# A change to a kernel

A Trainium2 kernel in raw Bass. Each change is traced through the code before it is run; then its result is given, and at the end why.

## The inputs

From the reference program:

~~~python
kernel_name = 'mk_early_fusion_d1_tok_img512_r4_7e329e'
~~~

The reference program's inputs, by name, type and shape:

~~~text
x: float32 [8, 1, 128, 128]
txt: float32 [8, 128, 128]
L0_tok_W1_w: float32 [128, 256]
L0_tok_W1_b: float32 [128]
L0_tok_W1_sw: float32 [128, 256]
L0_tok_W1_sb: float32 [128]
L0_tok_W2_w: float32 [128, 256]
L0_tok_W2_b: float32 [128]
L0_tok_W2_sw: float32 [128, 256]
L0_tok_W2_sb: float32 [128]
L0_tok_W3_w: float32 [128, 128]
L0_tok_W3_b: float32 [128]
L0_tok_eps_in1: float32 [256]
L0_tok_eps_out1: float32 [128]
L0_tok_eps_in2: float32 [256]
L0_tok_eps_out2: float32 [128]
L0_attn_Wq: float32 [128, 256]
L0_attn_bq: float32 [256]
L0_attn_Wk: float32 [128, 256]
L0_attn_bk: float32 [256]
L0_attn_Wv: float32 [128, 128]
L0_attn_bv: float32 [128]
L0_ffn_gate_w: float32 [8, 128]
L0_ffn_w1: float32 [8, 512, 128]
L0_ffn_w2: float32 [8, 128, 512]
L0_ffn_w3: float32 [8, 512, 128]
L0_ffn_sw1: float32 [512, 128]
L0_ffn_sw2: float32 [128, 512]
~~~

## The kernel

This version passes the check below. Parts that the changes do not touch are left out, as marked.

~~~python
import math
import numpy as np
import concourse.bass as bass
from concourse import mybir
from contextlib import ExitStack
B, IMG_SIDE, PATCH = 8, 128, 16
SIDE = IMG_SIDE // PATCH
N_IMG, N_TXT = SIDE * SIDE, 128
SEQ = N_IMG + N_TXT
D = 128
T = B * SEQ // 128
PAIRS = B // 2
TJ = 3
PT = TJ * 128
HEADS, DH = 8, 16
HS = 2 * HEADS
HSC = 8
LAM = 0.5
KC = PATCH * PATCH // 128
E, I = 8, 512
IC = I // 128
SLOT_TILES = (B * SEQ + E * 127) // 128
EPS = 1e-5
NPART = 3
Q_PARTS = (0, 1, 2, 0, 1, 0)
K_PARTS = (2, 1, 0, 1, 0, 0)
Q_COPIES = ((48, 0, 32), (80, 0, 16))
K_COPIES = ((48, 16, 32), (80, 32, 16))
SROWS = 16 * len(K_PARTS)
SHALF = SEQ - 128
W_COLS = dict(wq=2 * D, wk=2 * D, wv=D, w3=D, sw1=I, sw2=IC * D, gate=E)
C_COLS = dict(ident=128, ones=128, tri=128, pe=128, tile_no=SLOT_TILES, prio=E, token=T)
XW = D + 1
HB = XW + D
NSEP = 4
# ... lines 36 to 42 stand in the diff
def columns(cols):
    at, out = 0, {}
    for name, n in cols.items():
        out[name] = slice(at, at + n)
        at += n
    return out, at
def build_kernel(nc, xT, txt, wn, npack, rows, wpack, cpack, w13, w2, out):
# ... lines 50 to 55 left out
    hx_dram = nc.dram_tensor("hx_scratch", [B * SEQ + 1, XW], F32, kind="Internal").ap()
    hb_dram = nc.dram_tensor("hb_scratch", [B * SEQ + 1, HB], F32, kind="Internal").ap()
    ctx = ExitStack()
    with ctx:
        def sb(name, shape, dt=F32):
            return ctx.enter_context(nc.sbuf_tensor(name, shape, dt))
        def sem(name):
            return ctx.enter_context(nc.semaphore(name))
        bank = [ctx.enter_context(nc.psum_tensor(f"bank{i}", [128, 512], F32)) for i in range(8)]
        NST = 3
        SF = HS * PT // 2
# ... lines 67 to 74 left out
        x_sb = free_k[:, 0:1024].rearrange("p (c t) -> p c t", c=KC)
        wn_sb = free_k[:, 1024:2048].rearrange("p (m c n) -> p m c n", m=4, c=KC)
        np_sb = sb("np_sb", [128, NN])
        rows_sb = sb("rows_sb", [128, 2, 128])
# ... lines 79 to 82 left out
        def C(name):
            return c_sb[:, CC[name]]
# ... lines 85 to 87 left out
        noise = sb("noise", [128, 6])
# ... lines 89 to 92 left out
        wt = free_k[:, 2048:2304].rearrange("p (c n) -> p c n", c=KC)
        w1n = free_k[:, 2304:2560].rearrange("p (c n) -> p c n", c=KC)
        w2n = free_k[:, 2560:2816].rearrange("p (c n) -> p c n", c=KC)
        bn_ = sb("bn_", [128, 2])
        bq4 = sb("bq4", [128, 2])
        peb = sb("peb", [128, 128])
        g_sb = free_q[:, 0:512]
        inner = free_q[:, 512:1024]
        gm = free_q[:, 1024:1536]
        ex = free_q[:, 1536:2048]
        mu = free_q[:, 2048:2560]
        mr = free_q[:, 2560:3072]
# ... lines 105 to 107 left out
        stats = sb("stats", [128, T, 6])
        mv = sb("mv", [128, T, 2])
        ve = sb("ve", [128, T])
        rstd = sb("rstd", [128, T])
        ln_u = sb("ln_u", [128, T])
        ln_b = sb("ln_b", [128, T])
        NF = 4
        NW = 3
        f_ring = sb("f_ring", [128, NF, PT])
        r1, r1v = sb("r1", [128, PT]), sb("r1v", [128, PT])
        parts = sb("parts", [128, NF, NPART, PT], BF16)
# ... lines 119 to 121 left out
        q_st, k_st = [[stacks[:, (2 * i + m) * 2 * SF:(2 * i + m + 1) * 2 * SF].rearrange("p (g t) -> p g t", g=HS) for i in range(NST)] for m in range(2)]
# ... lines 123 to 127 left out
        GH = TJ * HEADS // 2
# ... lines 129 to 162 left out
        def carve(where, *shape):
            space, at = spaces[where]
            n = math.prod(shape)
            spaces[where][1] += n
            v = space[:, at:at + n]
# ... lines 168 to 173 left out
        xsT = carve("exp", NXT, D)
        sA = carve("exp", 2, I)
        gT = carve("exp", 2, I)
        NY = 4
# ... lines 178 to 184 stand in the diff
        hi0_done, r1_done, mid0_done, mid1_done = [sem(n) for n in ("hi0_done", "r1_done", "mid0_done", "mid1_done")]
        w_ld, w_cp = sem("w_ld"), sem("w_cp")
        dve_step, pool_step = sem("dve_step"), sem("pool_step")
# ... lines 188 to 194 stand in the diff
        hn_ready, hn_act = sem("hn_ready"), sem("hn_act")
        lnb_done = sem("lnb_done")
        tr_done = sem("tr_done")
        hnT_done = sem("hnT_done")
        bq_done = sem("bq_done")
# ... lines 200 to 210 stand in the diff
        s_ready, s_max = sem("s_ready"), sem("s_max")
        mx_evac, mx_split = sem("mx_evac"), sem("mx_split")
        st_ready, exp_done = sem("st_ready"), sem("exp_done")
        av_done, av_free = sem("av_done"), [sem("av_free0"), sem("av_free1")]
# ... lines 215 to 228 left out
        STACK_DMAS = len(Q_COPIES) + len(K_COPIES)
# ... lines 230 to 243 left out
        misc_no = {item: n for n, item in enumerate(misc_order)}
# ... lines 245 to 259 left out
                return hnT_done, copies(PAIRS + n)
            return (mx_evac, 2 * p + n + 1) if kind == "max" else (out_read, TJ * p + n + 1)
        ORDER = (0, 2, 1)
        def batches(j):
# ... lines 264 to 269 stand in the diff
            h_txt = h[:, :, :].rearrange("p (a j) d -> p a j d", j=TJ)
            txt_v = txt.rearrange("(a j) n d -> n a j d", j=2)
            sp.dma_start(np_sb[:, :], npack).then_inc(ld_np, 16)
            sp.dma_start(c_sb[:, 0:256], cpack[:, 0:256]).then_inc(ld_id, 16)
# ... lines 274 to 279 stand in the diff
            for j in range(2):
                sp.dma_start(h_txt[:, 1:PAIRS, 2 * j, :], txt_v[:, 1:PAIRS, j, :]).then_inc(ld_txt[1], 16)
            def ones_rows(b):
                v = k_st[b][SROWS:SROWS + NPART, :, :].rearrange("p g t -> p (g t)").rearrange("p (a c) -> p a c", c=128)
# ... lines 284 to 305 stand in the diff
                b = p % NST
                sp.wait_ge(part_ld[b][ch], 16 * 2 * NPART * (p // NST + 1))
# ... lines 308 to 328 stand in the diff
            def load_max(p, ch):
                sp.wait_ge(mx_evac, 2 * p + ch + 1)
                if p >= NST:
                    sp.wait_ge(st_ready, TJ * HEADS * (p - NST + 1))
                sp.dma_start(q_st[p % NST][SROWS:SROWS + NPART, HSC * ch:HSC * (ch + 1), :].rearrange("p g t -> p (g t)"), mx_p[:, ch, :])\
                    .then_inc(max_ld[p % NST][ch], 16)
            for ch in range(2):
                gather_parts(1, ch)
                copy_blocks(1, ch)
            for p in range(2, PAIRS):
                load_max(p - 2, 1)
                gather_parts(p, 0)
                copy_blocks(p, 0)
                load_max(p - 1, 0)
                gather_parts(p, 1)
                copy_blocks(p, 1)
# ... lines 345 to 348 left out
            for e, at in enumerate((0, 3, 11, 14, 17, 23)):
# ... lines 350 to 353 left out
                sp.wait_ge(st_ready, TJ * HEADS * 2 + at)
# ... lines 355 to 361 left out
            hx_v = hx_dram[1:B * SEQ + 1, :].rearrange("(t p) x -> p t x", p=128)
            hb_v = hb_dram[1:B * SEQ + 1, :].rearrange("(t p) x -> p t x", p=128)
# ... lines 364 to 375 left out
        def _(pool):
            steps = [0]
            def link(ins):
                steps[0] += 1
                ins.then_inc(pool_step, 1)
                pool.wait_ge(pool_step, steps[0])
# ... lines 382 to 387 left out
            def split(r):
                pool.wait_ge(f_done, r - 3)
                pool.wait_ge(part_ld[(r // 4 - 1) % NST][r % 4 // 2], 16 * 2 * NPART * ((r // 4 - 1) // NST + 1))
                f, pr = f_ring[:, r % NF, :], parts[:, r % NF, :, :]
# ... lines 392 to 398 stand in the diff
            for dst, name in ((ident_b, "ident"), (ones_b, "ones"), (tri_b, "tri")):
                if name == "tri":
                    pool.wait_ge(ld_c, 16)
# ... lines 402 to 413 stand in the diff
            link(pool.tensor_scalar(hnj[0:N_IMG, :, 1, D], hnj[0:N_IMG, :, 1, D], 1.0, -float(N_TXT), ALU.mult, ALU.add))
            link(pool.tensor_scalar(vals[:, :, 1], C("token"), C("token")[:, 0:1], None, ALU.subtract))
            link(pool.tensor_tensor(vals[:, :, 0], C("token"), vals[:, :, 1], ALU.subtract))
            pool.tensor_scalar(vals[:, :, 0], vals[:, :, 0], 1.0, 1.0, ALU.mult, ALU.add).then_inc(ids_done, 1)
            for r in (2, 3):
                f, pr = f_ring[:, r, :], parts[:, r, :, :]
                pool.wait_ge(r1_done, r + 1)
                pool.tensor_scalar(pr[:, 1, :], f, 1.0, 0.0, ALU.mult, ALU.add).then_inc(mid1_done, 1)
# ... lines 422 to 431 stand in the diff
            for t in range(T):
                pool.wait_ge(lane_done, 1 if t < T_EARLY else 2)
                pool.tensor_scalar(lanes[:, t, :], lane_no[:, :], lane_f[:, t:t + 1], None, ALU.is_equal).then_inc(lanes_pool, 1)
            def gather(dst, src, t, done):
                pool.indirect_dma_start(out=dst, out_offset=None, in_=src, in_offset=bass.IndirectOffsetOnAxis(ap=id_u[:, t:t + 1], axis=0),
                                        bounds_check=B * SEQ, oob_is_err=False).then_inc(done, 16)
# ... lines 438 to 448 left out
            for t in range(SLOT_TILES):
                pool.wait_ge(out_id, t + 1)
                pool.wait_ge(y_cp, t + 1)
                pool.indirect_dma_start(out=out, out_offset=bass.IndirectOffsetOnAxis(ap=out_u[:, t:t + 1], axis=0), in_=y_sb[:, t % NY, :], in_offset=None,
                                        bounds_check=B * SEQ - 1, oob_is_err=False).then_inc(stored[t % NY], 16)
                if t + AHEAD < SLOT_TILES:
                    gather_rows(t + AHEAD)
            for i in range(NY):
# ... lines 457 to 471 stand in the diff
                    act.activation(hn[:, t, 0:D], h[:, t, :], ACT.Identity, bias=ln_b[:, t:t + 1], scale=rstd[:, t:t + 1]).then_inc(hn_act, 1)
            def copy_hnT(n):
                if n >= PAIRS:
                    act.wait_ge(misc_ready, misc_no[("hnT", 0, n - PAIRS)] + 1)
                else:
                    act.wait_ge(tr_done, copies(n))
                c = PT * (n % PAIRS)
                src = mbank(("hnT", 0, n - PAIRS)) if n >= PAIRS else bank[(5, 4)[n % 2]]
                act.activation(hnT[:, c:c + PT], src[:, 0:PT], ACT.Copy).then_inc(hnT_done, 1)
# ... lines 481 to 489 left out
            def hi0(n):
                act.wait_ge(misc0_ready, n + 1)
                act.activation(parts[:, n, 0, :], bank[PROJ0_BANKS[n]][:, 0:PT], ACT.Identity, bias=bias_of(n)).then_inc(hi0_done, 1)
            def mid0(n):
                act.wait_ge(r1_done, n + 1)
                act.activation(parts[:, n, 1, :], f_ring[:, n, :], ACT.Copy).then_inc(mid0_done, 1)
            def evac_proj(p, n):
# ... lines 497 to 499 left out
                act.wait_ge(split_done[r % NF], r // NF)
                act.activation(f_ring[:, r % NF, :], mbank(item)[:, 0:PT], ACT.Identity, bias=bias_of(n)).then_inc(f_done, 1)
            def evac_max(p, ch):
# ... lines 503 to 506 left out
                act.activation(mx_p[:, ch, :], mbank(item)[0:NPART * HSC, 0:PT], ACT.Copy).then_inc(mx_evac, 1)
# ... lines 508 to 510 left out
                act.dma_start(q_st[p % NST][SROWS:SROWS + NPART, HSC * ch:HSC * (ch + 1), :].rearrange("p g t -> p (g t)"), mx_p[:, ch, :])\
                    .then_inc(max_ld[p % NST][ch], 16)
            def exp(p, hd, i):
                g = TJ * (HEADS * p + hd) + i
                act.wait_ge(st_ready, g + 1)
                half = g // GH
                if half >= 2:
                    act.wait_ge(av_done, 3 * (half - 1))
                act.activation(p_ring[:, half % 2, TJ * (hd % 4) + ORDER[i], :, :], bank[2 + g % 2][:, 0:2 * SEQ].rearrange("p (s q) -> p s q", s=2),
                               ACT.Exp).then_inc(exp_done, 1)
# ... lines 521 to 526 left out
            exp_gate(0)
            act.wait_ge(ld_wp, 16)
            act.activation(wq_s[:, :], W("wq"), ACT.Copy, scale=DH ** -0.5).then_inc(wq_done, 1)
            exp_gate(1)
            copy_hnT0_txt()
            copy_hnT0_img()
            act.wait_ge(bq_done, 1)
            hi0(0)
            hi0(1)
            mid0(0)
# ... lines 537 to 544 stand in the diff
            normalise(LN_LAST, 2)
            copy_hnT(2)
            copy_hnT(3)
            for p in range(PAIRS):
                for hd in range(HEADS):
# ... lines 550 to 565 left out
                    if hd in TURN_HEADS and p == PAIRS - 1:
                        copy_hnT(PAIRS + TURN_HEADS.index(hd))
# ... lines 568 to 575 left out
            copy_hnT(PAIRS + 3)
# ... lines 577 to 598 left out
        def _(dve):
            steps = [0]
            def link(ins):
                steps[0] += 1
                ins.then_inc(dve_step, 1)
                dve.wait_ge(dve_step, steps[0])
            def step(ins):
                steps[0] += 1
                ins.then_inc(dve_step, 1)
                return steps[0]
            def rsqrt_steps(y, v, u):
                yield dve.tensor_scalar(y.bitcast(I32), v.bitcast(I32), -0.5, float(0x5F3759DF), ALU.mult, ALU.add)
                for _ in range(3):
                    yield dve.tensor_tensor(u, v, y, ALU.mult)
                    yield dve.scalar_tensor_tensor(u, u, -0.5, y, ALU.mult, ALU.mult)
                    yield dve.scalar_tensor_tensor(y, u, 1.5, y, ALU.add, ALU.mult)
            def rsqrt(y, v, u):
                for ins in rsqrt_steps(y, v, u):
                    link(ins)
            link(dve.memset(mv[:, :, :], 1.0))
            dve.wait_ge(ld_np, 16)
# ... lines 620 to 622 left out
            link(dve.tensor_tensor(noise[:, :], eps, nz_y[:, :], ALU.mult))
            dve.wait_ge(ld_id, 16)
            for m in range(2):
                dve.tensor_scalar(diag[:, m, :], ident, noise[:, 4 + m:5 + m], None, ALU.mult).then_inc(diag_done, 1)
            hj = h[:, :, :].rearrange("p (a j) d -> p a j d", j=TJ)
            def ln_stats(ts):
                for t in ts:
                    ins = dve.bn_stats(stats[:, t, :], h[:, t, :])
                link(ins)
                for t in ts:
                    ins = dve.bn_aggr(mv[:, t, :], stats[:, t, :])
                link(ins)
            def ln_rstd(sl):
                link(dve.tensor_scalar(ve[:, sl], mv[:, sl, 1], EPS, None, ALU.add))
                rsqrt(rstd[:, sl], ve[:, sl], ln_u[:, sl])
            def ln_bias(sl):
                dve.scalar_tensor_tensor(ln_b[:, sl], mv[:, sl, 0], -1.0, rstd[:, sl], ALU.mult, ALU.mult).then_inc(lnb_done, 1)
            def ln_apply(ts):
# ... lines 641 to 683 stand in the diff
                pb = peb[:, :].rearrange("p (a d) -> p a d", a=1).to_broadcast([128, n, D])
                src = bank[4] if i == 0 else bank[5]
                at = D * (i == 2)
                link(dve.tensor_tensor(hj[:, a0:a0 + n, 1, :], src[:, at:at + n * D].rearrange("p (a d) -> p a d", a=n), pb, ALU.add))
            def bias_of(n):
                return N("bk")[:, n // 2:n // 2 + 1] if n % 2 else bq4[:, n // 2:n // 2 + 1]
            def rest0(n):
                dve.wait_ge(hi0_done, n + 1)
                dve.scalar_tensor_tensor(f_ring[:, n, :], bank[PROJ0_BANKS[n]][:, 0:PT], bias_of(n), parts[:, n, 0, :], ALU.add, ALU.subtract)\
                    .then_inc(r1_done, 1)
            def low0(n):
                dve.wait_ge(mid0_done, n + 1)
                dve.wait_ge(r1_done, n + 1)
                dve.tensor_tensor(parts[:, n, 2, :], f_ring[:, n, :], parts[:, n, 1, :], ALU.subtract).then_inc(split_done[n], 1)
            def take_v(p):
                item = ("proj", p, 4)
                dve.wait_ge(misc_ready, misc_no[item] + 1)
                bv = rows_sb[:, 1:2, :].rearrange("p a (h d) -> p a h d", d=DH).to_broadcast([128, TJ, HEADS, DH])
                dve.tensor_tensor(vaug[:, TJ * p:TJ * (p + 1), :, 0:DH], mbank(item)[:, 0:PT].rearrange("p (j h d) -> p j h d", j=TJ, d=DH),
                                  bv, ALU.add).then_inc(v_done, 1)
# ... lines 704 to 711 left out
            def split_steps(p, ch):
                dve.wait_ge(s_max, TJ * HEADS * p + GH * (ch + 1))
# ... lines 714 to 720 left out
                dve.wait_ge(dve_step, n)
                n = step(dve.tensor_tensor(mx_r[:, :, :], src, mx_s[:, ch, :, 0, :], ALU.subtract))
                yield
                dve.wait_ge(dve_step, n)
                n = step(dve.tensor_copy(mx_s[:, ch, :, 1, :], mx_r[:, :, :]))
                yield
                dve.wait_ge(dve_step, n)
# ... lines 728 to 737 left out
            def join_steps(p):
# ... lines 739 to 742 left out
                yield link(dve.scalar_tensor_tensor(o2v, ov[:, :, 1, :], -LAM, ov[:, :, 0, :], ALU.mult, ALU.add))
                yield link(dve.tensor_tensor(hp, hp, o2v, ALU.add))
                yield ln_stats(range(TJ * p, TJ * (p + 1)))
            def out_join(p):
                for _ in join_steps(p):
                    pass
            def choose(i):
                dve.wait_ge(lg_mm, i + 1)
                sl = (slice(0, T_EARLY), slice(T_EARLY, T))[i]
                n = sl.stop - sl.start
                def wide(ap):
                    return ap.rearrange("p (t a) -> p t a", a=1).to_broadcast([128, n, E])
                lgv = bank[RANK_BANK][:, E * sl.start:E * sl.stop].rearrange("p (t e) -> p t e", e=E)
                prio = C("prio").rearrange("p (a e) -> p a e", a=1).to_broadcast([128, n, E])
                link(dve.tensor_reduce(mxl[:, sl], lgv, AX.X, ALU.max))
                link(dve.tensor_tensor(oh[:, sl, :], lgv, wide(mxl[:, sl]), ALU.is_ge))
                link(dve.tensor_tensor(oh[:, sl, :], oh[:, sl, :], prio, ALU.mult))
                link(dve.tensor_reduce(mxl[:, sl], oh[:, sl, :], AX.X, ALU.max))
                link(dve.tensor_tensor(oh[:, sl, :], oh[:, sl, :], wide(mxl[:, sl]), ALU.is_equal))
                dve.tensor_copy(oh_b[:, sl, :], oh[:, sl, :]).then_inc(oh_done, 1)
            def lane_of(i):
                dve.wait_ge(rank_mm, i + 1)
                sl = (slice(0, T_EARLY), slice(T_EARLY, T))[i]
                rankv = bank[RANK_BANK][:, 128 + E * sl.start:128 + E * sl.stop].rearrange("p (t e) -> p t e", e=E)
                link(dve.tensor_tensor(lg[:, sl, :], rankv, oh[:, sl, :], ALU.mult))
                link(dve.tensor_reduce(rk[:, sl], lg[:, sl, :], AX.X, ALU.add))
                link(dve.tensor_copy(rk_i[:, sl], rk[:, sl]))
                link(dve.tensor_scalar(rk_i[:, sl], rk_i[:, sl], 7, None, ALU.arith_shift_right))
                link(dve.tensor_copy(hi_f[:, sl], rk_i[:, sl]))
                dve.scalar_tensor_tensor(lane_f[:, sl], hi_f[:, sl], -128.0, rk[:, sl], ALU.mult, ALU.add).then_inc(lane_done, 1)
            def lane_numbers():
                dve.wait_ge(lane_mm, 1)
                dve.tensor_copy(lane_no[:, :], bank[RANK_BANK][:, 384:512]).then_inc(lane_no_done, 1)
# ... lines 776 to 815 stand in the diff
                for t in LN_LAST:
                    n = step(dve.bn_stats(stats[:, t, :], h[:, t, :]))
                yield
                dve.wait_ge(dve_step, n)
                for t in LN_LAST:
                    n = step(dve.bn_aggr(mv[:, t, :], stats[:, t, :]))
                yield
                dve.wait_ge(dve_step, n)
                n = step(dve.tensor_scalar(ve[:, sl], mv[:, sl, 1], EPS, None, ALU.add))
                yield
                dve.wait_ge(dve_step, n)
                for ins in rsqrt_steps(rstd[:, sl], ve[:, sl], ln_u[:, sl]):
                    n = step(ins)
                    yield
                    dve.wait_ge(dve_step, n)
                yield ln_bias(sl)
            splitting, last_norm = iter(()), last_norm_steps()
            for a in range(TJ * HEADS):
                if a == GH - 2:
# ... lines 835 to 841 stand in the diff
            for p in range(PAIRS):
                for hd in range(HEADS):
                    if p + 1 < PAIRS:
                        for i in range(TJ):
                            row_max(p + 1, hd, i)
                            for _ in range(1 + (i == 1)):
                                next(splitting, None)
                            if p == 2 and hd in (1, 2, 3) and i == 1:
                                next(joining)
                        if hd % 4 == 3:
                            splitting = split_steps(p + 1, hd // 4)
                    elif hd == 0:
                        for _ in splitting:
                            pass
# ... lines 856 to 892 left out
            dve.tensor_tensor(tile_v[:, :, :, :], tile_oh[:, :, :].rearrange("p t (a n) -> p t a n", a=1).to_broadcast([128, T, 2, SLOT_TILES]),
                              vals[:, :, :].rearrange("p t (v a) -> p t v a", a=1).to_broadcast([128, T, 2, SLOT_TILES]), ALU.mult).then_inc(tile_done, 1)
# ... lines 895 to 899 left out
            def add_shared(tc):
                dve.wait_ge(sh_y, tc + 1)
                hv4 = h[:, 4 * tc:4 * tc + 4, :].rearrange("p t d -> p (t d)")
                dve.tensor_tensor(hv4, bank[SY_BANKS[tc]][:, :], hv4, ALU.add).then_inc(sh_add, 1)
# ... lines 904 to 907 left out
            dve.tensor_tensor(id_u[:, :], inv[:, SLOT_TILES:2 * SLOT_TILES], id_lo[:, :], ALU.add).then_inc(id_done, 1)
# ... lines 909 to 917 left out
            def gate(t):
# ... lines 919 to 922 left out
                dve.tensor_tensor(gT[:, t % 2, :], bank[UP_BANKS[1][t % 2]][:, :], sA[:, t % 2, :], ALU.mult).then_inc(gated, 1)
            def add_base(t):
# ... lines 925 to 929 left out
                dve.tensor_tensor(y_sb[:, t % NY, :], bank[Y_BANKS[t % 2]][:, 0:D], (x_first if t < NSEP else xs)[:, t, XW:HB], ALU.add).then_inc(y_cp, 1)
# ... lines 931 to 942 left out
        def _(pe):
            pe.wait_ge(ld_id, 16)
            pe.wait_ge(diag_done, 2)
            for m in range(2):
# ... lines 947 to 958 stand in the diff
                pe.wait_ge(ld_wp, 16)
                for a in ((0,), (1,), range(2, PAIRS))[i]:
                    dst = bank[5][:, D * (a - 1):D * a] if i else bank[4][:, 0:D]
                    ins = pe.matmul(dst, g_sb[:, 128 * a:128 * (a + 1)], W("w3"), start=True, stop=True)
                ins.then_inc(h_mm, 1)
            def transposes(n):
# ... lines 965 to 967 left out
                elif n < PAIRS:
                    pe.wait_ge(hn_act, len(LN_TEXT) + n - 1)
# ... lines 970 to 989 left out
            def proj0(n, img):
                pe.wait_ge(hnT_done, 2 if img else 1)
                pe.wait_ge(wq_done, 1)
                if n >= 2:
                    pe.wait_ge(act_done, 1)
                tok = [bank[PROJ0_BANKS[n]][:, 0:PT].rearrange("p (j t) -> p j t", j=TJ), hnT[:, 0:PT].rearrange("p (j t) -> p j t", j=TJ)]
                dst, src = [v[:, 1, :] if img else v[:, 0:TJ:2, :] for v in tok]
                ins = pe.matmul(dst, weight_of(n), src, start=True, stop=True)
                if img:
                    ins.then_inc(misc0_ready, 1)
# ... lines 1000 to 1005 left out
            def proj(p, n):
                tok = slice(PT * p, PT * (p + 1))
# ... lines 1008 to 1015 left out
                ins.then_inc(misc_ready, 1)
            def score(p, hd, i):
                g = TJ * (HEADS * p + hd) + i
# ... lines 1019 to 1025 stand in the diff
                    pe.wait_ge(s_max, g - 1)
                for s in range(2):
                    for r0, rn, bb in batches(j):
                        ins = pe.matmul(bank[g % 2][r0:r0 + rn, SEQ * s:SEQ * (s + 1)],
                                        q_st[p % NST][0:SROWS, 2 * hd + s, 128 * j + r0:128 * j + r0 + rn],
                                        k_st[p % NST][0:SROWS, 2 * hd + s, SEQ * bb:SEQ * (bb + 1)], start=True, stop=True)
                ins.then_inc(s_ready, 1)
            def max_rows(p, ch):
# ... lines 1034 to 1037 left out
                for j in range(TJ):
                    ins = pe.matmul(mbank(item)[0:NPART * HSC, 128 * j:128 * (j + 1)], mx_s[:, ch, j, :, :].rearrange("p s g -> p (s g)"), ident_b[:, :],
                                    start=True, stop=True)
                ins.then_inc(misc_ready, 1)
            def score_t(p, hd, i):
                g = TJ * (HEADS * p + hd) + i
                j = ORDER[i]
                if g % GH == 0:
                    pe.wait_ge(max_ld[p % NST][hd // 4], 16 * (p // NST + 1))
                    pe.wait_ge(ones_done, 16 * NST)
                if g == 0:
                    pe.wait_ge(act_done, 3)
                if g >= 2:
                    pe.wait_ge(exp_done, g - 1)
                for s in range(2):
                    for r0, rn, bb in batches(j):
                        ins = pe.matmul(bank[2 + g % 2][r0:r0 + rn, SEQ * s:SEQ * (s + 1)],
                                        k_st[p % NST][0:SROWS + NPART, 2 * hd + s, 128 * j + r0:128 * j + r0 + rn],
                                        q_st[p % NST][0:SROWS + NPART, 2 * hd + s, SEQ * bb:SEQ * (bb + 1)], start=True, stop=True)
                ins.then_inc(st_ready, 1)
            def weigh(half, u):
                p, hg = divmod(half, 2)
                pe.wait_ge(exp_done, GH * (half + 1) - 2 + u)
# ... lines 1061 to 1105 left out
            def ranks(i):
# ... lines 1107 to 1110 left out
                last = c1 // E - 1
                for u in range(last + 1):
                    a = max(c0, E * u)
                    ins = pe.matmul(rank[:, a:c1], (ones_b if u else tri_b)[:, :], ohv[:, a - E * u:c1 - E * u], start=(u == 0), stop=(u == last))
# ... lines 1115 to 1124 left out
            def sh_out(tc, rows=range(4)):
# ... lines 1126 to 1128 left out
                elif tc == 1:
# ... lines 1130 to 1132 left out
                for i in rows:
# ... lines 1134 to 1136 left out
                if rows[-1] == 3:
                    ins.then_inc(sh_y, 1)
            gates(0, 0)
            gates(0, 1)
            gates(1, 0)
# ... lines 1142 to 1152 stand in the diff
            proj(1, 0)
            for g in range(TJ * HEADS):
                if g in (1, 3, 5, 8):
                    proj(1, (1, 3, 5, 8).index(g) + 1)
                if g == 4:
                    image_tokens(2)
                if g == GH + 5:
# ... lines 1160 to 1164 left out
            for p in range(PAIRS):
                for hd in range(HEADS):
# ... lines 1167 to 1186 left out
                    last = p == PAIRS - 1
# ... lines 1188 to 1261 left out
            for t in range(SLOT_TILES):
# ... lines 1263 to 1267 left out
                last = t + 1 == SLOT_TILES
# ... lines 1269 to 1278 left out
def layouts(inputs):
# ... lines 1280 to 1283 left out
    wn = np.stack([g("tok_" + n).T.reshape(KC, 128, 128).transpose(1, 0, 2) for n in ("W1_w", "W1_sw", "W2_w", "W2_sw")], axis=1)
# ... lines 1285 to 1291 left out
    rows = np.stack([g("tok_W3_b"), g("attn_bv")])[None]
# ... lines 1293 to 1319 left out
~~~

## The check

Each version is built for the chip and then run in the instruction-level simulator with its race detector on. The run must end, and the outputs must be finite and agree with the reference within bounds. A version can fail by a data race, a semaphore race, a deadlock, NaN or inf, wrong values, a read of memory that it has not written, or a refusal by the build. The simulator fills memory that was never written with NaN and refuses most reads of bytes that still belong to an earlier tile.

## Change 1, to the kernel above

~~~diff
--- before.py
+++ after.py
@@ -36,7 +36,6 @@
 T_EARLY = 6
 NO_TOKEN = 4096.0
 GROUPS = (slice(0, 2 * N_IMG), slice(2 * N_IMG, 4 * N_IMG), slice(4 * N_IMG, B * N_IMG))
-REST = slice(2 * N_IMG, B * N_IMG)
 LN_FIRST, LN_TEXT, LN_LAST = (3, 4, 5), (6, 8, 9, 11), (7, 10)
 MISH_TOP = (math.exp(20.0) + 2.0) * math.exp(20.0)
 N_COLS = dict(ei1=KC, ei2=KC, eo1=1, eo2=1, b1=1, sb1=1, b2=1, sb2=1, bq=2, bk=2)
@@ -178,7 +177,7 @@
         y_sb = carve("exp", NY, D)
         AHEAD = 7
         assert spaces["stack"][1] <= 2 * SF and spaces["exp"][1] <= 2 * GH * 2 * SEQ
-        ld_x, ld_wn, ld_rows, ld_wp, ld_c, ld_id, ld_np = [sem(f"ld_{n}") for n in ("x", "wn", "rows", "wp", "c", "id", "np")]
+        ld_x, ld_xr, ld_wn, ld_rows, ld_wp, ld_c, ld_id, ld_np = [sem(f"ld_{n}") for n in ("x", "xr", "wn", "rows", "wp", "c", "id", "np")]
         ld_txt = [sem("ld_txt0"), sem("ld_txt1")]
         cast_done = sem("cast_done")
         wq_done = sem("wq_done")
@@ -188,7 +187,7 @@
         diag_done, eo_mm = sem("diag_done"), sem("eo_mm")
         noisy = sem("noisy")
         tok_mm = sem("tok_mm")
-        inner_done, mr_done, rec_done = sem("inner_done"), sem("mr_done"), sem("rec_done")
+        inner_done = sem("inner_done")
         ex_done = sem("ex_done")
         act_done = sem("act_done")
         h_mm = sem("h_mm")
@@ -200,11 +199,12 @@
         misc_ready, misc0_ready = sem("misc_ready"), sem("misc0_ready")
         out_read = sem("out_read")
         f_done = sem("f_done")
-        hi_done = sem("hi_done")
+        hi_done, mid_done = sem("hi_done"), sem("mid_done")
         split_done = [sem(f"split_done{i}") for i in range(NF)]
         part_ld = [[sem(f"part_ld{i}{c}") for c in range(2)] for i in range(NST)]
         stack_ld = [[sem(f"stack_ld{i}{c}") for c in range(2)] for i in range(NST)]
         max_ld = [[sem(f"max_ld{i}{c}") for c in range(2)] for i in range(NST)]
+        quarter_ld = sem("quarter_ld")
         init_done = sem("init_done")
         ones_done = sem("ones_done")
         v_done = sem("v_done")
@@ -264,6 +264,16 @@
             return {0: [(0, 128, 0)], 1: [(0, SHALF, 0), (SHALF, 128 - SHALF, 1)], 2: [(0, 128, 1)]}[j]
         def copies(n):
             return n + 2
+        def tok_bank(i, m):
+            at = GROUPS[i].start - (GROUPS[1].start if i else 0)
+            return bank[2 * (i > 0) + m][:, at:at + GROUPS[i].stop - GROUPS[i].start]
+        def part0(eng, m, part):
+            st, order = ((q_st[0], Q_PARTS), (k_st[0], K_PARTS))[m]
+            j = order.index(part)
+            eng.dma_start(st[16 * j:16 * (j + 1), 0:HSC, :].rearrange("p g t -> p (g t)"), parts[:, m, part, :]).then_inc(part_ld[0][0], 16)
+        def copy_quarter(eng, st, to, at, n, first):
+            g = slice(0, HSC // 2) if first else slice(HSC // 2, HSC)
+            eng.dma_start(st[to:to + n, g, :], st[at:at + n, g, :]).then_inc(quarter_ld if first else stack_ld[0][0], 16)
         block = ctx.enter_context(nc.Block())
         @block.sync
         def _(sp):
@@ -274,6 +284,7 @@
             sp.dma_start(wn_sb, wn).then_inc(ld_wn, 16)
             for j in range(2):
                 sp.dma_start(h[:, 2 * j, :], txt[j, :, :]).then_inc(ld_txt[0], 16)
+            sp.dma_start(x_sb[:, :, 2 * N_IMG:], xT[:, :, 2 * N_IMG:]).then_inc(ld_xr, 16)
             sp.dma_start(c_sb[:, 256:CN], cpack[:, 256:CN]).then_inc(ld_c, 16)
             sp.dma_start(wp_sb[:, :], wpack).then_inc(ld_wp, 16)
             sp.dma_start(rows_sb[:, :, :], rows.to_broadcast([128, 2, 128])).then_inc(ld_rows, 16)
@@ -284,22 +295,30 @@
                 o = ones_b[SROWS:SROWS + NPART, :].rearrange("p (a c) -> p a c", a=1).to_broadcast([NPART, HS * PT // 128, 128])
                 sp.dma_start(v, o).then_inc(ones_done, 16)
             def gather_pair0():
-                for part in range(NPART):
-                    for m, st, order in ((0, q_st[0], Q_PARTS), (1, k_st[0], K_PARTS)):
-                        if part < 2:
-                            sp.wait_ge((hi0_done, mid0_done)[part], m + 1)
-                        else:
-                            sp.wait_ge(split_done[m], 1)
-                        j = order.index(part)
-                        sp.dma_start(st[16 * j:16 * (j + 1), 0:HSC, :].rearrange("p g t -> p (g t)"), parts[:, m, part, :]).then_inc(part_ld[0][0], 16)
+                for m in range(2):
+                    sp.wait_ge(hi0_done, m + 1)
+                    part0(sp, m, 0)
+                for m in range(2):
+                    sp.wait_ge(mid0_done, m + 1)
+                    part0(sp, m, 1)
+                sp.wait_ge(split_done[0], 1)
+                part0(sp, 0, 2)
+            def copies_q0(first):
+                sp.wait_ge(part_ld[0][0], 16 * 2 * NPART)
+                for to, at, n in Q_COPIES:
+                    copy_quarter(sp, q_st[0], to, at, n, first)
             def gather_parts(p, ch):
                 b = p % NST
                 if p >= NST:
                     sp.wait_ge(st_ready, TJ * HEADS * (p - NST + 1))
                 for m, st, order in ((0, q_st[b], Q_PARTS), (1, k_st[b], K_PARTS)):
                     r = 4 * p + 2 * ch + m
-                    sp.wait_ge(split_done[r % NF], r // NF + 1)
-                    for j, part in enumerate(order[0:NPART]):
+                    for part in range(NPART):
+                        j = order.index(part)
+                        if part < 2:
+                            sp.wait_ge((hi_done, mid_done)[part], r - 3)
+                        else:
+                            sp.wait_ge(split_done[r % NF], r // NF + 1)
                         sp.dma_start(st[16 * j:16 * (j + 1), HSC * ch:HSC * (ch + 1), :].rearrange("p g t -> p (g t)"),
                                      parts[:, r % NF, part, :]).then_inc(part_ld[b][ch], 16)
             def copy_blocks(p, ch):
@@ -308,21 +327,26 @@
                 for st, copies in ((q_st[b], Q_COPIES), (k_st[b], K_COPIES)):
                     for to, at, n in copies:
                         sp.dma_start(st[to:to + n, HSC * ch:HSC * (ch + 1), :], st[at:at + n, HSC * ch:HSC * (ch + 1), :]).then_inc(stack_ld[b][ch], 16)
-            def gather_second():
-                for part in range(NPART):
-                    for m, st, order in ((0, q_st[0], Q_PARTS), (1, k_st[0], K_PARTS)):
-                        if part < 2:
-                            sp.wait_ge((hi0_done, mid1_done)[part], (3, 1)[part] + m)
-                        else:
-                            sp.wait_ge(split_done[2 + m], 1)
-                        j = order.index(part)
-                        sp.dma_start(st[16 * j:16 * (j + 1), HSC:HS, :].rearrange("p g t -> p (g t)"), parts[:, 2 + m, part, :]).then_inc(part_ld[0][1], 16)
+            def gather_second(part, m):
+                if part < 2:
+                    sp.wait_ge((hi0_done, mid1_done)[part], (3, 1)[part] + m)
+                else:
+                    sp.wait_ge(split_done[2 + m], 1)
+                st, order = ((q_st[0], Q_PARTS), (k_st[0], K_PARTS))[m]
+                j = order.index(part)
+                sp.dma_start(st[16 * j:16 * (j + 1), HSC:HS, :].rearrange("p g t -> p (g t)"), parts[:, 2 + m, part, :]).then_inc(part_ld[0][1], 16)
             sp.wait_ge(cast_done, CASTS)
             ones_rows(0)
             ones_rows(1)
             gather_pair0()
-            copy_blocks(0, 0)
-            gather_second()
+            gather_second(0, 0)
+            gather_second(0, 1)
+            gather_second(1, 0)
+            copies_q0(True)
+            copies_q0(False)
+            gather_second(1, 1)
+            gather_second(2, 0)
+            gather_second(2, 1)
             copy_blocks(0, 1)
             sp.wait_ge(h_mm, 3)
             ones_rows(2)
@@ -392,7 +416,8 @@
                 pool.tensor_scalar(pr[:, 0, :], f, 1.0, 0.0, ALU.mult, ALU.add).then_inc(hi_done, 1)
                 pool.wait_ge(hi_done, r - 3)
                 link(pool.tensor_tensor(r1[:, :], f, pr[:, 0, :], ALU.subtract))
-                link(pool.tensor_scalar(pr[:, 1, :], r1[:, :], 1.0, 0.0, ALU.mult, ALU.add))
+                pool.tensor_scalar(pr[:, 1, :], r1[:, :], 1.0, 0.0, ALU.mult, ALU.add).then_inc(mid_done, 1)
+                pool.wait_ge(mid_done, r - 3)
                 pool.tensor_tensor(pr[:, 2, :], r1[:, :], pr[:, 1, :], ALU.subtract).then_inc(split_done[r % NF], 1)
                 pool.wait_ge(split_done[r % NF], r // NF + 1)
             pool.wait_ge(ld_id, 16)
@@ -402,12 +427,6 @@
                 pool.tensor_copy(dst[:, :], C(name)).then_inc(cast_done, 1)
             pool.wait_ge(init_done, INIT)
             pool.wait_ge(cast_done, CASTS)
-            last = GROUPS[2]
-            pool.wait_ge(ex_done, 2)
-            link(pool.tensor_scalar(gm[:, last], ex[:, last], 1.0, 2.0, ALU.mult, ALU.add))
-            link(pool.tensor_tensor(mu[:, last], gm[:, last], ex[:, last], ALU.mult))
-            link(pool.tensor_scalar(mu[:, last], mu[:, last], MISH_TOP, 0.0, ALU.min, ALU.add))
-            pool.tensor_scalar(mr[:, last], mu[:, last], 1.0, 2.0, ALU.mult, ALU.add).then_inc(mr_done, 1)
             hnj = hn[:, :, :].rearrange("p (a j) x -> p a j x", j=TJ)
             link(pool.tensor_copy(hn[:, :, D], C("token")))
             link(pool.tensor_scalar(hnj[:, :, 0, D], hnj[:, :, 0, D], 1.0, float(N_IMG), ALU.mult, ALU.add))
@@ -422,10 +441,6 @@
                 pool.wait_ge(mid1_done, r - 1)
                 pool.tensor_tensor(pr[:, 2, :], f, pr[:, 1, :], ALU.subtract).then_inc(split_done[r], 1)
                 pool.wait_ge(split_done[r], 1)
-            pool.wait_ge(rec_done, 1)
-            link(pool.tensor_tensor(mu[:, last], mu[:, last], ex[:, last], ALU.mult))
-            pool.tensor_tensor(g_sb[:, last], mu[:, last], inner[:, last], ALU.mult).then_inc(act_done, 1)
-            pool.wait_ge(act_done, 3)
             for r in range(4, 4 * PAIRS):
                 split(r)
             pool.wait_ge(lane_no_done, 1)
@@ -457,15 +472,17 @@
                 pool.wait_ge(stored[i], 16 * len(range(i, SLOT_TILES, NY)))
         @block.scalar
         def _(act):
-            act.dma_start(x_sb, xT).then_inc(ld_x, 16)
+            act.dma_start(x_sb[:, :, GROUPS[0]], xT[:, :, GROUPS[0]]).then_inc(ld_x, 16)
             def exp_gate(i):
-                c = (GROUPS[0], REST)[i]
-                n = c.stop - c.start
-                act.wait_ge(noisy, 3)
+                c = GROUPS[i]
                 act.wait_ge(tok_mm, 2 * i + 1)
-                act.activation(ex[:, c], bank[2 * i][:, 0:n], ACT.Exp, bias=bn_[:, 0:1]).then_inc(ex_done, 1)
+                act.activation(ex[:, c], tok_bank(i, 0), ACT.Exp, bias=bn_[:, 0:1]).then_inc(ex_done, 1)
                 act.wait_ge(tok_mm, 2 * i + 2)
-                act.activation(inner[:, c], bank[2 * i + 1][:, 0:n], ACT.Identity, bias=bn_[:, 1:2]).then_inc(inner_done, 1)
+                act.activation(inner[:, c], tok_bank(i, 1), ACT.Identity, bias=bn_[:, 1:2]).then_inc(inner_done, 1)
+            def copies_k0(first):
+                act.wait_ge(part_ld[0][0], 16 * 2 * NPART)
+                for to, at, n in K_COPIES:
+                    copy_quarter(act, k_st[0], to, at, n, first)
             def normalise(ts, k):
                 act.wait_ge(lnb_done, k)
                 for t in ts:
@@ -537,8 +554,13 @@
             mid0(1)
             hi0(2)
             hi0(3)
+            act.wait_ge(split_done[1], 1)
+            part0(act, 1, 2)
+            exp_gate(2)
+            copies_k0(True)
+            copies_k0(False)
+            copy_hnT(1)
             normalise(LN_TEXT, 1)
-            copy_hnT(1)
             for n in range(4):
                 evac_proj(1, n)
             evac_max(0, 0)
@@ -641,43 +663,52 @@
                 for t in ts:
                     dve.tensor_scalar(hn[:, t, 0:D], h[:, t, :], mv[:, t, 0:1], rstd[:, t:t + 1], ALU.subtract, ALU.mult)\
                         .then_inc(hn_ready, 1)
-            dve.wait_ge(ld_wn, 16)
-            dve.wait_ge(eo_mm, 1)
-            for m, wdst in enumerate((w1n, w2n)):
-                for kc in range(KC):
-                    ins = dve.scalar_tensor_tensor(wt[:, kc, :], bank[6][:, 128 * m:128 * (m + 1)], noise[:, 2 * m + kc:2 * m + kc + 1],
-                                                   wn_sb[:, 2 * m + 1, kc, :], ALU.mult, ALU.mult)
-                link(ins)
-                dve.tensor_tensor(wdst[:, :, :], wt[:, :, :], wn_sb[:, 2 * m, :, :], ALU.add).then_inc(noisy, 1)
-                dve.wait_ge(noisy, m + 1)
+            def norm_steps(sl):
+                n = step(dve.tensor_scalar(ve[:, sl], mv[:, sl, 1], EPS, None, ALU.add))
+                yield
+                dve.wait_ge(dve_step, n)
+                for ins in rsqrt_steps(rstd[:, sl], ve[:, sl], ln_u[:, sl]):
+                    n = step(ins)
+                    yield
+                    dve.wait_ge(dve_step, n)
             for m, (bb, ss) in enumerate((("b1", "sb1"), ("b2", "sb2"))):
                 ins = dve.scalar_tensor_tensor(bn_[:, m:m + 1], N(ss), noise[:, 4 + m:5 + m], N(bb), ALU.mult, ALU.add)
             ins.then_inc(noisy, 1)
             dve.tensor_scalar(bq4[:, :], N("bq"), DH ** -0.5, None, ALU.mult).then_inc(bq_done, 1)
-            dve.wait_ge(noisy, 3)
-            def tok_bank(i, m):
-                at = GROUPS[i].start - (REST.start if i else 0)
-                return bank[2 * (i > 0) + m][:, at:at + GROUPS[i].stop - GROUPS[i].start]
-            def both_factors(i):
+            dve.wait_ge(ld_wn, 16)
+            dve.wait_ge(eo_mm, 1)
+            def noisy_weights(m, wdst, beside=iter(())):
+                for kc in range(KC):
+                    n = step(dve.scalar_tensor_tensor(wt[:, kc, :], bank[6][:, 128 * m:128 * (m + 1)], noise[:, 2 * m + kc:2 * m + kc + 1],
+                                                      wn_sb[:, 2 * m + 1, kc, :], ALU.mult, ALU.mult))
+                    next(beside, None)
+                dve.wait_ge(dve_step, n)
+                dve.tensor_tensor(wdst[:, :, :], wt[:, :, :], wn_sb[:, 2 * m, :, :], ALU.add).then_inc(noisy, 1)
+                next(beside, None)
+                dve.wait_ge(noisy, m + 2)
+            noisy_weights(0, w1n)
+            dve.wait_ge(ld_txt[0], 32)
+            ln_stats((0, 2))
+            norm_txt = norm_steps(slice(0, TJ, 2))
+            noisy_weights(1, w2n, norm_txt)
+            def mish(i, beside=iter(())):
                 c = GROUPS[i]
-                dve.wait_ge(inner_done, 2 if i else 1)
-                return dve.scalar_tensor_tensor(inner[:, c], tok_bank(i, 0), bn_[:, 0:1], inner[:, c], ALU.add, ALU.mult)
-            def mish(i):
-                c = GROUPS[i]
-                dve.wait_ge(ex_done, 2 if i else 1)
-                link(dve.scalar_tensor_tensor(mu[:, c], ex[:, c], 2.0, ex[:, c], ALU.add, ALU.mult))
-                link(dve.tensor_scalar(mr[:, c], mu[:, c], MISH_TOP, 2.0, ALU.min, ALU.add))
+                dve.wait_ge(ex_done, i + 1)
+                n = step(dve.scalar_tensor_tensor(mu[:, c], ex[:, c], 2.0, ex[:, c], ALU.add, ALU.mult))
+                next(beside, None)
+                dve.wait_ge(dve_step, n)
+                n = step(dve.tensor_scalar(mr[:, c], mu[:, c], MISH_TOP, 2.0, ALU.min, ALU.add))
+                next(beside, None)
+                dve.wait_ge(dve_step, n)
                 n = step(dve.reciprocal(ex[:, c], mr[:, c]))
-                m = step(both_factors(i))
-                dve.wait_ge(dve_step, n)
-                link(dve.scalar_tensor_tensor(mu[:, c], mu[:, c], MISH_TOP, ex[:, c], ALU.min, ALU.mult))
-                dve.wait_ge(dve_step, m)
+                dve.wait_ge(inner_done, i + 1)
+                m = step(dve.scalar_tensor_tensor(inner[:, c], tok_bank(i, 0), bn_[:, 0:1], inner[:, c], ALU.add, ALU.mult))
+                dve.wait_ge(dve_step, n)
+                n = step(dve.scalar_tensor_tensor(mu[:, c], mu[:, c], MISH_TOP, ex[:, c], ALU.min, ALU.mult))
+                next(beside, None)
+                dve.wait_ge(dve_step, n)
                 dve.tensor_tensor(g_sb[:, c], mu[:, c], inner[:, c], ALU.mult).then_inc(act_done, 1)
-            def mish_last():
-                c = GROUPS[2]
-                link(both_factors(2))
-                dve.wait_ge(mr_done, 1)
-                dve.reciprocal(ex[:, c], mr[:, c]).then_inc(rec_done, 1)
+                next(beside, None)
             def image_tokens(i):
                 a0, n = ((0, 1), (1, 1), (2, PAIRS - 2))[i]
                 dve.wait_ge(h_mm, i + 1)
@@ -776,40 +807,56 @@
             def ln_scale(t0, t1):
                 ln_rstd(slice(t0, t1))
                 ln_apply(range(t0, t1))
-            dve.wait_ge(ld_txt[0], 32)
-            ln_stats((0, 2))
-            link(dve.tensor_scalar(ve[:, 0:TJ:2], mv[:, 0:TJ:2, 1], EPS, None, ALU.add))
-            steps_txt = rsqrt_steps(rstd[:, 0:TJ:2], ve[:, 0:TJ:2], ln_u[:, 0:TJ:2])
-            for _ in range(3):
-                link(next(steps_txt))
-            mish(0)
-            for ins in steps_txt:
-                link(ins)
+            mish(0, norm_txt)
+            next(norm_txt, None)
             dve.wait_ge(ld_rows, 16)
             dve.wait_ge(ld_c, 16)
-            link(dve.tensor_tensor(peb[:, :], C("pe"), rows_sb[:, 0, :], ALU.add))
-            image_tokens(0)
-            ln_apply((0,))
-            ln_stats((1,))
-            ln_apply((2,))
-            ln_rstd(slice(1, 2))
+            n = step(dve.tensor_tensor(peb[:, :], C("pe"), rows_sb[:, 0, :], ALU.add))
+            next(norm_txt, None)
+            dve.wait_ge(dve_step, n)
+            def image_norm():
+                yield image_tokens(0)
+                n = step(dve.bn_stats(stats[:, 1, :], h[:, 1, :]))
+                yield
+                dve.wait_ge(dve_step, n)
+                n = step(dve.bn_aggr(mv[:, 1, :], stats[:, 1, :]))
+                yield
+                dve.wait_ge(dve_step, n)
+                yield from norm_steps(slice(1, 2))
+            TEXT = (3, 5) + LN_TEXT
+            def text_steps():
+                yield from norm_txt
+                for t in (0, 2):
+                    yield ln_apply((t,))
+                dve.wait_ge(ld_txt[1], 32)
+                for t in TEXT:
+                    n = step(dve.bn_stats(stats[:, t, :], h[:, t, :]))
+                    yield
+                dve.wait_ge(dve_step, n)
+                for t in TEXT:
+                    n = step(dve.bn_aggr(mv[:, t, :], stats[:, t, :]))
+                    yield
+                dve.wait_ge(dve_step, n)
+            text = text_steps()
+            for _ in image_norm():
+                next(text, None)
             ln_apply((1,))
-            mish(1)
+            mish(1, text)
+            for _ in text:
+                pass
             rest0(0)
             rest0(1)
             low0(0)
             low0(1)
             rest0(2)
             rest0(3)
-            dve.wait_ge(ld_txt[1], 32)
-            ln_stats((3, 5) + LN_TEXT)
             image_tokens(1)
             ln_stats((4,))
             ln_rstd(slice(TJ, T))
             ln_apply(LN_FIRST)
             ln_bias(slice(TJ, T))
-            mish_last()
             take_v(0)
+            mish(2)
             def last_norm_steps():
                 sl = slice(7, 11, 3)
                 yield image_tokens(2)
@@ -835,7 +882,7 @@
                     take_v(1)
                 row_max(0, a // TJ, a % TJ)
                 next(splitting, None)
-                if a >= 3:
+                for _ in range((a >= 3) + (a >= GH + 4)):
                     next(last_norm, None)
                 if (a + 1) % GH == 0:
                     splitting = split_steps(0, a // GH)
@@ -947,12 +994,13 @@
                 ins = pe.matmul(bank[6][:, 128 * m:128 * (m + 1)], C("ones"), diag[:, m, :], start=True, stop=True)
             ins.then_inc(eo_mm, 1)
             def gates(i, m):
-                c = (GROUPS[0], REST)[i]
-                n = c.stop - c.start
-                pe.wait_ge(ld_x, 16)
-                pe.wait_ge(noisy, m + 1)
+                c = GROUPS[i]
+                pe.wait_ge(ld_xr if i else ld_x, 16)
+                pe.wait_ge(noisy, m + 2)
+                if i == 2:
+                    pe.wait_ge(act_done, 2)
                 for kc in range(KC):
-                    ins = pe.matmul(bank[2 * i + m][:, 0:n], (w1n, w2n)[m][:, kc, :], x_sb[:, kc, c], start=(kc == 0), stop=(kc == KC - 1))
+                    ins = pe.matmul(tok_bank(i, m), (w1n, w2n)[m][:, kc, :], x_sb[:, kc, c], start=(kc == 0), stop=(kc == KC - 1))
                 ins.then_inc(tok_mm, 1)
             def image_tokens(i):
                 pe.wait_ge(act_done, i + 1)
@@ -1019,7 +1067,10 @@
                 j = ORDER[i]
                 if g < 2:
                     pe.wait_ge(r1_done, 3 + g)
-                if g % GH == 0:
+                if g == 0:
+                    pe.wait_ge(part_ld[0][0], 16 * 2 * NPART)
+                    pe.wait_ge(quarter_ld, 16 * STACK_DMAS)
+                elif g % GH == 0 or g == GH // 2:
                     pe.wait_ge(part_ld[p % NST][hd // 4], 16 * 2 * NPART * (p // NST + 1))
                     pe.wait_ge(stack_ld[p % NST][hd // 4], 16 * STACK_DMAS * (p // NST + 1))
                 if g >= 2:
@@ -1142,11 +1193,16 @@
             gates(1, 1)
             image_tokens(0)
             transposes0_txt()
-            for n in range(4):
-                proj0(n, False)
+            proj0(0, False)
             transposes0_img()
-            for n in range(4):
-                proj0(n, True)
+            proj0(1, False)
+            proj0(0, True)
+            proj0(1, True)
+            for img in (False, True):
+                for n in (2, 3):
+                    proj0(n, img)
+            gates(2, 0)
+            gates(2, 1)
             proj(0, 4)
             image_tokens(1)
             transposes(1)
~~~

### Trace

1. Hunks in order.
- `REST` goes. `ld_xr`, `mid_done`, `quarter_ld` arrive; `mr_done`, `rec_done` go.
- `tok_bank`, `part0`, `copy_quarter` become shared helpers: banks 0 to 3, `part_ld[0][0]`, `quarter_ld`, `stack_ld[0][0]`.
- SP: loads the rest of `x_sb`; pair 0 gathers are split up; Q copies go in two quarters; `gather_parts` waits per part.
- Pool: `split` signals `mid_done`; its share of the last mish is removed.
- Act: `exp_gate` runs per group; it sends one K part, copies K quarters, and runs `copy_hnT(1)` before `normalise(LN_TEXT, 1)`.
- DVE: the `noisy` order changes; `norm_steps`, `mish(i, beside)`, `image_norm`, `text_steps` interleave; `last_norm` advances faster late on.
- PE: gates run per group, `score` waits on quarters, `proj0` is reordered.

2. Input load. `GROUPS` is 0:128, 128:256, 256:512. Act loads columns 0:128 on `ld_x`, SP loads 128:512 on `ld_xr`. `gates(i, m)` waits `ld_xr if i else ld_x`, 16 each, one DMA each. All columns are written before their reads.

3. `noisy` counts. The bias write now comes first (1), then `w1n` (2), `w2n` (3). `gates` waits `m + 2`, so 2 for `w1n` and 3 for `w2n`. Act lost `wait_ge(noisy, 3)`: is `bn_` ready? Act waits `tok_mm`, which follows PE's wait for noisy 2, itself after the bias instruction. DVE's own read in `mish` follows its wait `noisy, m + 2`. `wt` is rewritten for m=1 only after the m=0 add finished, by that same wait. Closed.

4. PSUM banks 2 and 3. `tok_bank(1, m)` is columns 0:128, `tok_bank(2, m)` columns 128:384. Can `gates(2, 0)` write bank 2 while group 1 is being read? PE waits `act_done` 2. That count is raised by DVE alone, after mish(1), whose read of `tok_bank(1, 0)` waited `inner_done` 2, which is after both Act reads. So bank 2 and bank 3 are idle. The Trainium skill's PSUM page says `first_mm` clears the bits over the whole bank but leaves data, and group 1 is consumed anyway. `score_t` at g=0 waits `act_done` 3, after the last DVE and Act reads.

5. `proj0` reordering. Matmuls now alternate around `transposes0_img`. Each is a single-matmul group with `start=True`, so bits cleared between the text and image halves cost nothing. `misc0_ready` still rises in n order 0, 1, 2, 3, matching `hi0(n)`. n=2, 3 wait `act_done` 1, and score's `r1_done` 3+g on banks 0 and 1 fits their banks. New overlap: `proj0(1, False)` may run while Act copies the image transpose, since it needs only `hnT_done` 1. `PROJ0_BANKS` and the transpose's bank are left out; the passing order already kept all text projections alive across that transpose. Not settled by a printed line, but nothing printed contradicts it.

6. Mish on DVE. For i=2: `mu` waits `ex_done` 3; `mr` waits mu's step; reciprocal overwrites `ex` after mu's step, which read it; `inner` waits `inner_done` 3; the second `mu` waits the reciprocal; the product waits a step number above the `inner` step's, which covers both. The formula equals the one used for groups 0 and 1, with the same clamp, so no overflow is introduced.

7. Generators. `norm_txt` has 11 yields (variance, then 10 rsqrt steps). `noisy_weights(1)` takes 3, `mish(0)` 4, then two singles: 9. `text_steps` takes the last two, and resuming past the eleventh performs the final wait before `ln_apply((0,))`. `image_norm` yields 14 times; text has 2+2+6+6 = 16 of them, so `mish(1, text)` finishes it, including the aggregate wait's predecessor. Is mv of the TEXT tiles complete before `ln_rstd(slice(TJ, T))`? `mish(1, text)` runs the final `dve.wait_ge(dve_step, n)`. The image rstd is waited on because the `for` exhausts `image_norm`. Columns 0, 2 and column 1 of `rstd`, `ve`, `ln_u` are disjoint. `ld_txt[1]` reaches 32 for tiles 3, 5, 6, 8, 9, 11, exactly TEXT.

8. Bank 4 order: `image_tokens(0)` is issued as the first act of `image_norm`, before any `hn_ready`, so transposes waiting on `hn_ready` still follow the DVE read. `hn_ready` counts tiles 0, 2, 1 as before.

9. Pair 0 gathers. SP issues five parts, Act the sixth, `part0(act, 1, 2)` after `split_done[1]` 1. `part_ld[0][0]` totals 96. Can another increment fill that wait? The next are from `gather_parts(3, 0)`, after `st_ready` 24, which lies behind these waits. Act's wait on `split_done[1]` precedes the increment of split(5), because Pool waits `part_ld[0][0]` 96, which includes Act's own DMA.

10. Quarter copies. Q gives 2 DMAs and K 2 per quarter: `quarter_ld` 64, `stack_ld[0][0]` 64, both the `STACK_DMAS` count. The first quarter covers groups 0:4, heads 0 and 1, g=0..5. At g = `GH // 2` = 6 PE waits `stack_ld[0][0]` 64. Copies write rows 48:96 from rows 0:48, after part 96 is met on each issuing queue, so DMA ordering rests on a semaphore, as the Trainium skill's DMA page requires. The second quarter's bytes are disjoint from PE's reads.

11. Pool `split`. r=4 raises `mid_done` to 1; `gather_parts(1, 0)` m=0 waits r-3 = 1; at r=15 both are 12. The low part reads `pr[:, 1, :]` after its wait. `r1` is reused only after the `split_done` wait. `order.index(part)` gives 2, 1, 0 for K, the same placement.

12. Deadlock. Act: hi0, mid0, `split_done[1]` (DVE low0(1), which needs mid0(1), earlier on Act), `exp_gate(2)` (PE gates(2) needs `act_done` 2, before rest0 on DVE), `copies_k0` (SP needs hi0, mid0, low0(0) and `cast_done` from Pool). Then `copy_hnT(1)` needs `transposes(1)`, of tiles 3, 4, 5, which DVE normalises in `ln_apply(LN_FIRST)`. Does `transposes(1)` wait on `hn_act`? The printed `elif` gives n=2 a count of 5, i.e. tile 7; the branch before it is left out, but n=1 needs no Act tile. DVE `image_tokens(1)` needs `h_mm` 2, which PE issues after gates(2), with no wait on Act's later work. `mish(2)` follows, and PE's `image_tokens(2)` at g=4 needs only it; DVE's `last_norm` asks for `h_mm` 3 at a=3, after row_max of g=3. No cycle found.

13. Reuse of free areas. SP waits `h_mm` 3 before `ones_rows(2)`; PE's gates(2) and `image_tokens(2)` precede that in order, and mish(2) precedes `act_done` 3. The aliasing lines are left out, but every printed reader lies behind that wait.

14. Weighing. No fault was met. The riskiest new access is `gates(2, m)` writing banks 2 and 3, closed by `pe.wait_ge(act_done, 2)`; next the quarter reads, closed by the `quarter_ld` and g=6 waits. What remains is the unseen branch of `transposes(1)` and the bank of the image transpose. The forecast is a pass.

Verdict before the run: it passes the check (chance of passing: 86 in 100).

### Result

The version passed the check.

## Why change 1 passed

A near version failed with a semaphore race:

~~~text
SemaphoreRace: PE (I-2499) waits for semaphore $100 ld_x >= 16, which can be met by Activation (I-621) (incremented it to 16) and also by SP (I-57) (incremented it to 32): on hardware the wait may pass after either.
~~~

From that version to this one:

~~~diff
--- before.py
+++ after.py
@@ -178,5 +178,5 @@
         AHEAD = 7
         assert spaces["stack"][1] <= 2 * SF and spaces["exp"][1] <= 2 * GH * 2 * SEQ
-        ld_x, ld_wn, ld_rows, ld_wp, ld_c, ld_id, ld_np = [sem(f"ld_{n}") for n in ("x", "wn", "rows", "wp", "c", "id", "np")]
+        ld_x, ld_xr, ld_wn, ld_rows, ld_wp, ld_c, ld_id, ld_np = [sem(f"ld_{n}") for n in ("x", "xr", "wn", "rows", "wp", "c", "id", "np")]
         ld_txt = [sem("ld_txt0"), sem("ld_txt1")]
         cast_done = sem("cast_done")
@@ -285,5 +285,5 @@
             for j in range(2):
                 sp.dma_start(h[:, 2 * j, :], txt[j, :, :]).then_inc(ld_txt[0], 16)
-            sp.dma_start(x_sb[:, :, 2 * N_IMG:], xT[:, :, 2 * N_IMG:]).then_inc(ld_x, 16)
+            sp.dma_start(x_sb[:, :, 2 * N_IMG:], xT[:, :, 2 * N_IMG:]).then_inc(ld_xr, 16)
             sp.dma_start(c_sb[:, 256:CN], cpack[:, 256:CN]).then_inc(ld_c, 16)
             sp.dma_start(wp_sb[:, :], wpack).then_inc(ld_wp, 16)
@@ -996,5 +996,5 @@
             def gates(i, m):
                 c = GROUPS[i]
-                pe.wait_ge(ld_x, 32 if i else 16)
+                pe.wait_ge(ld_xr if i else ld_x, 16)
                 pe.wait_ge(noisy, m + 2)
                 if i == 2:
~~~

The image now arrives by two DMAs on two issuing engines: Act loads `x_sb[:, :, GROUPS[0]]` and SP loads `x_sb[:, :, 2 * N_IMG:]`. PE needs the first part for `gates(0, m)` and the second for `gates(1, m)` and `gates(2, m)`. The line that keeps this right is `pe.wait_ge(ld_xr if i else ld_x, 16)`, with SP's DMA raising `ld_xr`: each semaphore then has one DMA and one meaning at 16.

In the near version both DMAs raised `ld_x`, and `gates` waited for `32 if i else 16`. Nothing orders SP's DMA behind Act's or behind PE's wait for 16, so the value 16 does not say which part has landed. The message names exactly this: PE's wait `ld_x >= 16` can be met by Activation's DMA and also by SP's. In the run shown Activation brought it to 16 and SP to 32; had SP's landed first, group 0's matmuls could have read unloaded columns.

The rule comes from the message, and the Trainium skill's DMA page supports it: two DMAs in flight on one semaphore can fill each other's count, partial engine increments included, so each needs its own when a wait counts only one of them and the other is ordered after neither that wait nor the DMA it counts. On a chip the near version could read stale input; that is not run.

The trace in hindsight. The forecast was right. Step 2 decided it: separate semaphores, "16 each, one DMA each", though it did not say what sharing one would break; step 14 ranked `gates(2, m)` on banks 2 and 3 as riskiest instead. Step 7's "`image_norm` yields 14 times" holds: it yields `image_tokens(0)`, two for the statistics and 11 from `norm_steps`. The text count "2+2+6+6 = 16" treats the first 2 as yields of `norm_txt`; nine advances before leave two of its 11, so 16 stands too. Step 5 rested on the left-out `PROJ0_BANKS` and transpose bank, step 12 on a left-out branch of `transposes`, step 13 on left-out aliasing; the pass settles these for the simulator's check.

To carry over. When one load is split into DMAs issued from two engines and a reader waits for only one part, check that each part has its own semaphore, or that the other part's DMA is ordered after that wait or after the DMA it counts, since otherwise a partial count on a shared one does not say which DMA landed.
